# A change to a kernel

A Trainium2 kernel in raw Bass. Each change is traced through the code before it is run; then its result is given, and at the end why.

## The inputs

From the reference program:

~~~python
kernel_name = 'mk_xattn_ffn_d1_seqx_r8_32c9e2'
~~~

The reference program's inputs, by name, type and shape:

~~~text
x: float32 [8, 256, 128]
ctx_1024: float32 [8, 64, 128]
L0_xattn_Wq: float32 [128, 128]
L0_xattn_bq: float32 [128]
L0_xattn_Wk: float32 [128, 128]
L0_xattn_bk: float32 [128]
L0_xattn_Wv: float32 [128, 128]
L0_xattn_bv: float32 [128]
L0_xattn_Wo: float32 [128, 128]
L0_xattn_bo: float32 [128]
L0_ffn_norm1_w: float32 [128]
L0_ffn_norm2_w: float32 [128]
L0_ffn_Wq: float32 [128, 128]
L0_ffn_Wdkv: float32 [64, 128]
L0_ffn_Wuk: float32 [128, 64]
L0_ffn_Wuv: float32 [128, 64]
L0_ffn_Wo: float32 [128, 128]
L0_ffn_ln_g: float32 [64]
L0_ffn_ln_b: float32 [64]
L0_ffn_gate_w: float32 [4, 128]
L0_ffn_gate_b: float32 [4]
L0_ffn_W1: float32 [4, 512, 128]
L0_ffn_b1: float32 [4, 512]
L0_ffn_W2: float32 [4, 128, 512]
L0_ffn_b2: float32 [4, 128]
~~~

## The kernel

This version passes the check below. Parts that the changes do not touch are left out, as marked.

~~~python
from contextlib import ExitStack
import concourse.bass as bass
import numpy as np
from concourse import mybir
F32 = mybir.dt.float32
F16 = mybir.dt.float16
BF16 = mybir.dt.bfloat16
I32 = mybir.dt.int32
ALU = mybir.AluOpType
ACT = mybir.ActivationFunctionType
AX_X = mybir.AxisListType.X
P = 128
B, T, D = 8, 256, 128
S = 64
TT = T // P
NT = B * TT
PAIRS = B // 2
LN_EPS, RMS_EPS = 1e-5, 1e-6
TOPK = 11
WARM = 8
GAIN = 64.0
LOWEST = -3.0e38
WKT, WVT, WQB, WO, BKV, CTX, BO = 0, 128, 256, 385, 513, 515, 1027
PACK1 = BO + D
H, DH, L = 16, 8, 64
SCALE = float(DH) ** -0.5
SROWS = 4 * DH + 1
RING = 4
CHUNK = 2 * (T + P)
UNITS = H // 2
MAXU = 3 * H // 4
WQ, WQR, WDKV, WOF, N1, N2, ROPE = 0, 128, 256, 320, 448, 449, 450
WUK, WUKR, WUV, LNG, LNB = 962, 1090, 1218, 1346, 1347
PACK2 = 1348
E, HID = 4, 512
HK = HID // P
REGION = TT * B + 1
SLOTS = NT + E - 1
RING3 = 4
ROW = 2 * D + 1
NOWHERE = 2 * NT * P
W1, TOKEN, B1, W2 = 0, 2048, 2065, 2081
PACK3 = W2
GATE, N2ROW, GB, RANK, EDGE, SLOT, SLOTP, B2 = 0, 512, 640, 644, 648, 712, 731, 750
PACK4 = B2 + E * D
def build(nc, x, pack1, dft_x, dft_k, inv, pack2, pack3, pack4, sorted_rows, out):
    with ExitStack() as ctx:
        def sb(name, shape, dt=F32):
            return ctx.enter_context(nc.sbuf_tensor(name, shape, dt))
        def sem(name):
            return ctx.enter_context(nc.semaphore(name))
        PS = ctx.enter_context(nc.psum_tensor("PS", [P, 8, 512], F32))
        X = sb("X", [P, NT, D])
        XB = sb("XB", [P, NT, D])
        XN = sb("XN", [P, NT, D])
# ... lines 56 to 78 left out
        def tiles(a, par, g):
            return a[:].rearrange("p (g a c h) d -> p g c a (h d)", a=2, c=2, h=TT)[:, g, par]
# ... lines 81 to 102 left out
        vst = sb("vst", [P, 2, TT, H, P])
# ... lines 104 to 111 left out
        EX = [PS[:, 2 * n:2 * n + 2, :].rearrange("p a b -> p (a b)") for n in range(2)]
        AV = PS[:, 6, :]
        def blocks(a, first):
            return bass.AP(a.tensor, a.offset + first, [list(a.ap[0]), [P * H // 2, 2 * TT], [P + DH, H // 2], [1, DH]])
        MISC = PS[:, 7, :]
        def tile_of(a, b, t=0, n=1):
            return a[:].rearrange("p n d -> p (n d)")[:, bass.ds(b * T + t * P, n * P)]
        ones_ok, ones_in = sem("ones_ok"), sem("ones_in")
        settled = sem("settled")
        w3 = sb("w3", [P, PACK3])
        w4 = sb("w4", [P, PACK4])
        tri = sb("tri", [P, P], BF16)
        onesb = sb("onesb", [P, P], BF16)
        blank = sb("blank", [P, ROW])
        rows = sb("rows", [P, 2, TT, ROW])
        sq = sb("sq", [P, TT, P], BF16)
        ssq = sb("ssq", [P, TT])
        sqe = sb("sqe", [P, TT])
        rr = sb("rr", [P, TT])
        dot = sb("dot", [P, TT, E, D], BF16)
        logit = sb("logit", [P, TT, E])
        lead = sb("lead", [P, TT, 1])
        tied = sb("tied", [P, TT, E])
        hit = sb("hit", [P, TT, E], BF16)
        cum = sb("cum", [P, E], BF16)
        place = sb("place", [P, TT, E])
        pos = sb("pos", [P, 2, TT], I32)
        pad_at = sb("pad_at", [1, E], I32)
        full = sb("full", [1, E, NT])
        count = sb("count", [1, E])
        ends = sb("ends", [1, E])
        beyond = sb("beyond", [1, SLOTS, E])
        skip = sb("skip", [1, SLOTS, E])
        shift = sb("shift", [1, E])
        base = sb("base", [1, SLOTS])
        chosen = sb("chosen", [1, SLOTS])
        slot_row = sb("slot_row", [1, SLOTS], I32)
        slot_b = sb("slot_b", [1, SLOTS], I32)
        slot_h = sb("slot_h", [1, SLOTS], I32)
        w1h = [sb(f"w1h{c}", [P, E * P], F16) for c in range(HK)]
        w1l = [sb(f"w1l{c}", [P, E * P], F16) for c in range(HK)]
        second = [sb(f"second{c}", [P, E * D]) for c in range(HK)]
        yh = sb("yh", [P, 2, P], F16)
        yl = sb("yl", [P, 2, P], F16)
        late, used = vst[:].rearrange("p a t h c -> p (a t h c)"), 0
        def view(*shape):
            nonlocal used
            n = int(np.prod(shape))
            used += n
            names = "abc"[:len(shape)]
            dims = {c: m for c, m in zip(names, shape)}
            return late[:, used - n:used].rearrange(f"p ({' '.join(names)}) -> p {' '.join(names)}", **dims)
        srt = view(RING3, ROW)
        hT3, res, fin = view(2, HK, P), view(2, D), view(2, D)
        where = sb("where", [P, 2], I32)
        w3_in, w3_ok, w4_in, w4_ok, blank_ok = (sem(n) for n in ("w3_in", "w3_ok", "w4_in", "w4_ok", "blank_ok"))
        ssq_ok, sqe_ok, rr_ok, xs_ok, rows_ok, logit_ok, choice, hit_ok, place_pe, place_ok, pos_ok, cum_ok = (
            sem(n) for n in ("ssq_ok", "sqe_ok", "rr_ok", "xs_ok", "rows_ok", "logit_ok", "choice", "hit_ok",
                             "place_pe", "place_ok", "pos_ok", "cum_ok"))
        sent, pad_in = [sem("sent0"), sem("sent1")], sem("pad_in")
        total_pe, table, slots_ok = sem("total_pe"), sem("table"), sem("slots_ok")
        srt_in = [sem(f"srt_in{k}") for k in range(RING3)]
        yT_pe, yh_ok, yl_ok, hid_pe, out_pe, res_ok, where_ok, fin_ok, w1_halves = (sem(n) for n in (
            "yT_pe", "yh_ok", "yl_ok", "hid_pe", "out_pe", "res_ok", "where_ok", "fin_ok", "w1_halves"))
        second_in = sem("second_in")
        relu_ok = [sem("relu_ok0"), sem("relu_ok1")]
        put = [sem("put0"), sem("put1")]
        w2_in, ids, w2_ok = sem("w2_in"), sem("ids"), sem("w2_ok")
        a_stats, a_aggr, a_eps, a_rstd, hs_ok, xn1_ok = (sem(n) for n in (
            "a_stats", "a_aggr", "a_eps", "a_rstd", "hs_ok", "xn1_ok"))
        prep_pe, hT_sb, q_tmp, q_sum, q_hi, q_ok = (sem(n) for n in (
            "prep_pe", "hT_sb", "q_tmp", "q_sum", "q_hi", "q_ok"))
        lat_sb, l_stats, l_aggr, l_eps, l_rstd, latn_ok, latT_sb = (sem(n) for n in (
            "lat_sb", "l_stats", "l_aggr", "l_eps", "l_rstd", "latn_ok", "latT_sb"))
        k_tmp, k_sum, k_hi, k_ok, v_sb = (sem(n) for n in ("k_tmp", "k_sum", "k_hi", "k_ok", "v_sb"))
        stack_in, m_in = sem("stack_in"), [sem("m_in0"), sem("m_in1")]
        max_pe, max_ok, m_pe, m_neg = sem("max_pe"), sem("max_ok"), sem("m_pe"), sem("m_neg")
        sc_pe, exp_ok, mask_ok, av_pe = sem("sc_pe"), sem("exp_ok"), sem("mask_ok"), sem("av_pe")
        rec_ok, attn_ok, fin_pe, x2_ok, vst_ok = (sem(n) for n in (
            "rec_ok", "attn_ok", "fin_pe", "x2_ok", "vst_ok"))
        av_sb, nbias_ok = sem("av_sb"), sem("nbias_ok")
        x_in = [sem(f"x_in{c}") for c in range(4)]
        w1_in, fx_in, fk_in, iv_in = sem("w1_in"), sem("fx_in"), sem("fk_in"), sem("iv_in")
        stats_a, stats_b, var_eps, rstd_ok, xn_ok, xb_ok = (sem(n) for n in (
            "stats_a", "stats_b", "var_eps", "rstd_ok", "xn_ok", "xb_ok"))
        consts, bias_rows = sem("consts"), sem("bias_rows")
        fold_pe, fold_sb, kqv_pe, kqv_sb = sem("fold_pe"), sem("fold_sb"), sem("kqv_pe"), sem("kqv_sb")
        kdft_pe, kdft_sb, xdft_pe, prod_ok, cross_ok = (sem(n) for n in (
            "kdft_pe", "kdft_sb", "xdft_pe", "prod_ok", "cross_ok"))
        mean_pe, topk, mean_exp_in, mean_exp, soft_ok, x1_pe, x1_ok = (sem(n) for n in (
            "mean_pe", "topk", "mean_exp_in", "mean_exp", "soft_ok", "x1_pe", "x1_ok"))
        circ_in = [sem(f"circ_in{b}") for b in range(B)]
        block = ctx.enter_context(nc.Block())
        def table_of(eng, table, first, n, most):
            return nc.values_load_multi_w_load_instructions(
                table[0:1, bass.ds(first, n)], engines=[eng.engine], min_val=0, max_val=most,
                skip_runtime_bounds_check_because="the table's entries are made from counts of tokens")[1]
        def hidden_tile(c):
            return w3[:, W1:W1 + E * HID].rearrange("p (e c k) -> p e c k", e=E, c=HK)[:, :, c]
        def by_expert(a):
            return a[:].rearrange("p (e k) -> p e k", e=E)
        def group(q, ahead):
            return RING3 + ahead if not isinstance(q, int) or q == 0 else SLOTS % RING3
        def later(s, n):
            return not isinstance(s, int) or s + n < SLOTS
        def has(b):
            return not isinstance(b, int) or 0 <= b < B
        def steps(eng, first, last):
            for i in range(first, 2):
                yield i, i % 2
            with eng.Fori(1, 3) as pair:
                yield 2 * pair, 0
                yield 2 * pair + 1, 1
            for i in range(6, last + 1):
                yield i, i % 2
        def slots(eng):
            for k in range(RING3):
                yield 0, k
            with eng.Fori(1, SLOTS // RING3) as q:
                for k in range(RING3):
                    yield q, k
            for k in range(SLOTS % RING3):
                yield SLOTS // RING3, k
        def early(i):
            return isinstance(i, int) and i < 0
        def wait(eng, s, value):
            if not isinstance(value, int) or value > 0:
                eng.wait_ge(s, value)
        def settle(eng, b):
            if not isinstance(b, int):
                eng.sem_inc(settled, 1)
        def stack(sp, b, par):
            wait(sp, sc_pe, UNITS * (b - 1))
            settle(sp, b)
            for n, done, dst in ((0, q_ok, qs), (1, k_ok, ks)):
                sp.wait_ge(done, b + 1)
                settle(sp, b)
                for c in range(4):
                    part = c // 2 if n == 0 else c % 2
                    sp.dma_start(dst[DH * c:DH * c + DH, par, :, :], parts[:, n, part, :]).then_inc(stack_in, 16)
        def m_row(sp, b, par, half):
            sp.wait_ge(m_neg, 2 * b + half + 1)
            settle(sp, b)
            wait(sp, sc_pe, UNITS * (b - 1))
            settle(sp, b)
            sp.dma_start(qs[4 * DH:SROWS, par, 8 * half:8 * half + 8, :], mneg[:, half, :]).then_inc(m_in[half], 16)
        def pad(eng, half):
            eng.wait_ge(slots_ok, 1)
            for at in table_of(eng, pad_at, half * E // 2, E // 2, (REGION * E - 1) * P):
                eng.dma_start(sorted_rows[bass.ds(at, P)], blank[:]).then_inc(pad_in, 16)
        @block.sync
        def _(sp):
# ... lines 264 to 275 left out
            for n in range(E - 1):
                at = (REGION * E + n) * P
                sp.dma_start(sorted_rows[at:at + P], blank[:]).then_inc(pad_in, 16)
            for i, par in steps(sp, -2, 8):
                if has(i + 1):
# ... lines 281 to 290 left out
            for q, k in slots(sp):
                s = RING3 * q + k
                at = sp.value_load(slot_row[0:1, bass.ds(s, 1)], min_val=0, max_val=(REGION * E + E - 2) * P)
                if not isinstance(q, int) or q:
                    sp.wait_ge(yT_pe, s - RING3 + 1)
                    sp.wait_ge(res_ok, s - RING3 + 1)
                    sp.wait_ge(where_ok, s - RING3 + 1)
                sp.dma_start(srt[:, k, :], sorted_rows[bass.ds(at, P)]).then_inc(srt_in[k], 16)
            for n in range(2):
                sp.wait_ge(put[n], 16 * ((SLOTS + 1 - n) // 2))
        def negate(act, b, half):
            act.wait_ge(m_pe, 2 * b + half + 1)
            wait(act, m_in[half], 16 * b)
            act.activation(mneg[:, half, :], MISC[0:H // 2, 0:T], ACT.Copy, scale=-1.0).then_inc(m_neg, 1)
        def high_half(act, b, n, total, high):
            act.wait_ge(total, b + 1)
            wait(act, stack_in, 128 * b)
            act.activation(parts[:, n, 0, :], qk[:], ACT.Copy).then_inc(high, 1)
        def scaled(act, b):
            act.wait_ge(nbias_ok, b + 1)
            wait(act, prep_pe, 6 * b - 5)
            settle(act, b)
            for t in range(TT):
                act.activation(hs[:, t, :], tile_of(X, b, t), ACT.Identity, bias=nbias[:, 1, t:t + 1],
                               scale=ars[:, 1, t:t + 1]).then_inc(hs_ok, 1)
# ... lines 316 to 335 left out
        def _(act):
# ... lines 337 to 341 left out
            for c in range(HK):
                act.dma_start(second[c][:], pack3[:, W2 + E * D * c:W2 + E * D * (c + 1)]).then_inc(second_in, 16)
            act.dma_start(w4[:], bass.AP(pack4.tensor, pack4.offset, [[0, P], [1, PACK4]])).then_inc(w4_in, 16)
            for n in range(4):
                act.wait_ge(kdft_pe, n + 1)
# ... lines 347 to 406 left out
            def high_features(s, par):
                act.wait_ge(yT_pe, s + 1)
                wait(act, hid_pe, 2 * s - 2)
                act.activation(yh[:, par, :], PS[:, 0, 0:P], ACT.Copy).then_inc(yh_ok, 1)
            def relus(s, par, at):
                act.wait_ge(hid_pe, 2 * s + 1)
                wait(act, out_pe, s - 1)
                settle(act, s)
                for c in range(HK // 2):
                    act.activation(hT3[:, par, c], PS[:, 1 + 2 * par, P * c:P * c + P], ACT.Relu,
                                   bias=w3[:, B1:B1 + E * HK][:, bass.ds(at, HK)][:, c:c + 1]).then_inc(relu_ok[0], 1)
            act.wait_ge(slots_ok, 4)
            columns = table_of(act, slot_h, 0, 1, HK * (E - 1))
# ... lines 420 to 430 left out
        def mask(pool, n, u):
            p = probs[:, u % RING, :]
            pool.wait_ge(exp_ok, n + 1)
            settle(pool, n)
            for blocks in (p[:, 0:2 * T].rearrange("p (h q) -> p h q", h=2)[:, :, 0:P],
                           p[:, 2 * T:CHUNK].rearrange("p (h q) -> p h q", h=2)):
                pool.affine_select(out=blocks, in_=blocks, compare_op=ALU.is_ge, fill=0.0, base=0,
                                   pattern=[[0, 2], [1, P]], channel_multiplier=-1).then_inc(mask_ok, 1)
        @block.gpsimd
        def _(pool):
# ... lines 441 to 456 left out
            for c in range(4):
                pool.wait_ge(stats_b, 4 * (c + 1))
                pool.tensor_scalar(rstd[:, 4 * c:4 * c + 4, 0:1], mv[:, 4 * c:4 * c + 4, 1:2], 1e-5, None,
                                   ALU.add).then_inc(var_eps, 1)
                pool.wait_ge(var_eps, c + 1)
                pool.tensor_tensor(rstd[:, 4 * c:4 * c + 4, 1:2], rstd[:, 4 * c:4 * c + 4, 0:1],
                                   half[:, 0:4].rearrange("p (a b) -> p a b", b=1), ALU.pow).then_inc(rstd_ok, 1)
            pool.wait_ge(w1_in, 16)
            for c in range(4):
                pool.wait_ge(x_in[c], 16)
                for t in range(4 * c, 4 * c + 4):
                    pool.tensor_tensor(XB[:, t, :], X[:, t, :], w1[:, BO:BO + D], ALU.add).then_inc(xb_ok, 1)
            pool.memset(tri[:], 1.0).then_inc(w4_ok, 1)
            pool.memset(onesb[:], 1.0).then_inc(w4_ok, 1)
# ... lines 471 to 477 left out
            pool.wait_ge(w3_in, 16)
            pool.tensor_copy(blank[:, 2 * D:ROW], w3[:, TOKEN + NT:TOKEN + NT + 1]).then_inc(blank_ok, 1)
            pool.tensor_scalar(w3[:, W1:W1 + E * HID], w3[:, W1:W1 + E * HID], w2[:, N2:N2 + 1], GAIN,
                               ALU.mult, ALU.mult).then_inc(w3_ok, 1)
            pool.tensor_scalar(w3[:, B1:B1 + E * HK], w3[:, B1:B1 + E * HK], GAIN, None, ALU.mult).then_inc(w3_ok, 1)
            pool.wait_ge(w4_in, 16)
            gate = w4[:, GATE:GATE + E * D].rearrange("p (e d) -> p e d", e=E)
            pool.tensor_tensor(gate, gate, w4[:, N2ROW:N2ROW + D].rearrange("p (e d) -> p e d", e=1).broadcast_to(
                [P, E, D]), ALU.mult).then_inc(w4_ok, 1)
            for c in range(HK):
                pool.wait_ge(w1_halves, HK + c)
                pool.tensor_tensor(by_expert(w1l[c]), hidden_tile(c), by_expert(w1h[c]), ALU.subtract).then_inc(
                    w1_halves, 1)
            for i, par in steps(pool, -2, 9):
                for u in range(UNITS):
                    if has(i):
                        mask(pool, UNITS * i + u, u)
                    if (u == 0 and has(i + 2) and not (early(i) and has(i + 1))) or (u == 3 and early(i) and not has(i + 1)):
                        b = i + 2 if u == 0 else i + 3
                        pool.wait_ge(a_aggr, TT * (b + 1))
                        wait(pool, hs_ok, TT * b)
                        wait(pool, xn1_ok, TT * b)
                        settle(pool, b)
                        pool.tensor_scalar(aeps[:, 0, :], amv[:, :, 1], LN_EPS, None, ALU.add).then_inc(a_eps, 1)
                        pool.tensor_scalar(aeps[:, 1, :], amv[:, :, 1], 1.0 + RMS_EPS, LN_EPS * RMS_EPS,
                                           ALU.mult, ALU.add).then_inc(a_eps, 1)
                        pool.wait_ge(a_eps, 2 * b + 2)
                        pool.tensor_tensor(ars[:], aeps[:], half[:, 0:2 * TT].rearrange("p (a b) -> p a b", b=TT),
                                           ALU.pow).then_inc(a_rstd, 1)
                    if u == 4 and has(i + 2):
                        b = i + 2
                        pool.wait_ge(l_aggr, TT * (b + 1))
                        wait(pool, latn_ok, TT * b)
                        settle(pool, b)
                        pool.tensor_scalar(leps[:], lmv[:, :, 1], LN_EPS, None, ALU.add).then_inc(l_eps, 1)
                        pool.wait_ge(l_eps, b + 1)
                        pool.tensor_tensor(lrs[:], leps[:], half[:, 0:TT], ALU.pow).then_inc(l_rstd, 1)
                    if u == (7 if has(i) else 0) and has(i - 1):
                        b = i - 1
                        pool.wait_ge(ssq_ok, TT * b + TT)
                        wait(pool, rr_ok, b)
                        settle(pool, b)
                        pool.tensor_scalar(sqe[:], ssq[:], 1.0 / D, RMS_EPS, ALU.mult, ALU.add).then_inc(sqe_ok, 1)
                        pool.wait_ge(sqe_ok, b + 1)
                        wait(pool, rows_ok, TT * b)
                        settle(pool, b)
                        pool.tensor_tensor(rr[:], sqe[:], half[:, 0:TT], ALU.pow).then_inc(rr_ok, 1)
                    if u == (7 if has(i) else 0) and has(i - 1):
                        b, n = i - 1, 1 - par
                        pool.wait_ge(x2_ok, b + 1)
                        wait(pool, sent[n], 16 * (b - n))
                        settle(pool, b)
                        for t in range(TT):
                            pool.tensor_tensor(rows[:, n, t, D:2 * D], tile_of(X, b, t), tile_of(XN, b, t),
                                               ALU.add).then_inc(xs_ok, 1)
                        pool.tensor_copy(rows[:, n, :, 2 * D], w3[:, bass.ds(TT * b + TOKEN, TT)]).then_inc(xs_ok, 1)
                    if u == (6 if has(i) else 4) and has(i - 2):
                        b = i - 2
                        pool.wait_ge(pos_ok, b + 1)
                        pool.wait_ge(xs_ok, (TT + 1) * (b + 1))
                        settle(pool, b)
                        for t in range(TT):
                            pool.indirect_dma_start(sorted_rows, bass.IndirectOffsetOnAxis(ap=pos[:, par, t:t + 1], axis=0),
                                                    rows[:, par, t, :], None).then_inc(sent[par], 16)
            pool.wait_ge(slots_ok, 4)
            def residual(q, k):
                s, par = RING3 * q + k, k % 2
                at = pool.value_load(slot_b[0:1, bass.ds(s, 1)], min_val=0, max_val=D * (E - 1))
                pool.wait_ge(srt_in[k], 16 * (q + 1))
                wait(pool, fin_ok, s - 1)
                settle(pool, s)
                pool.tensor_tensor(res[:, par, :], srt[:, k, D:2 * D], w4[:, B2:B2 + E * D][:, bass.ds(at, D)],
                                   ALU.add).then_inc(res_ok, 1)
            residual(0, 0)
            for q, k in slots(pool):
                s, par = RING3 * q + k, k % 2
                if not isinstance(s, int) or s + 1 < SLOTS:
                    residual(q + (k + 1) // RING3, (k + 1) % RING3)
                pool.wait_ge(fin_ok, s + 1)
                settle(pool, s)
                pool.indirect_dma_start(out.rearrange("b t d -> (b t) d"),
                                        bass.IndirectOffsetOnAxis(ap=where[:, par:par + 1], axis=0), fin[:, par, :],
                                        None, bounds_check=NT * P - 1, oob_is_err=False).then_inc(put[par], 16)
        def scores(pe, b, par, u):
            n = UNITS * b + u
            if u == 0:
                pe.wait_ge(m_in[0], 16 * (b + 1))
            if u == 4:
                pe.wait_ge(m_in[1], 16 * (b + 1))
            wait(pe, exp_ok, n - 1)
            for j in range(2):
                pe.matmul(EX[u % 2][:, T * j:T * j + T], ks[:, par, 2 * u + j, 0:P],
                          qs[:, par, 2 * u + j, :], start=True, stop=True)
            for j in range(2):
                ins = pe.matmul(EX[u % 2][:, 2 * T + P * j:2 * T + P * j + P], ks[:, par, 2 * u + j, P:T],
                                qs[:, par, 2 * u + j, P:T], start=True, stop=True)
            ins.then_inc(sc_pe, 1)
        def weigh(pe, b, par, u):
            n = UNITS * b + u
            pe.wait_ge(mask_ok, 2 * n + 2)
            if u == 0:
                wait(pe, av_sb, b)
                pe.wait_ge(v_sb, b + 1)
            for j in range(2):
                h = 2 * u + j
                out = AV[:, T * (h // 8):T * (h // 8) + T]
                pe.matmul(out, vst[:, par, 0, h, :], probs[:, u % RING, T * j:T * j + T], start=(h % 8 == 0),
                          stop=False, skip_group_check=True)
                ins = pe.matmul(out[:, P:T], vst[:, par, 1, h, :], probs[:, u % RING, 2 * T + P * j:2 * T + P * j + P],
                                start=False, stop=(h % 8 == 7), skip_group_check=True)
            ins.then_inc(av_pe, 1)
        def maxima(pe, b, par, v):
            n = MAXU * b + v
            if v == 0:
                pe.wait_ge(stack_in, 128 * (b + 1))
            wait(pe, max_ok, n - 1)
            bank = PS[:, 4 + v % 2, :]
            g, r = v // 3, v % 3
            rows = 4 * DH
            if r < 2:
                for j in range(2):
                    h = 4 * g + 2 * r + j
                    pe.matmul(bank[:, T * j:T * j + T], qs[0:rows, par, h, P:T], ks[0:rows, par, h, :],
                              start=(j == 0), stop=False, skip_group_check=True)
                ins = pe.matmul(bank.rearrange("p (h k) -> p h k", h=2)[:, :, P:T], identb[:], causal[:, 0:2, :],
                                start=False, stop=True, skip_group_check=True)
            else:
                for j in range(4):
                    h = 4 * g + j
# ... lines 607 to 611 left out
        def turn_maxima(pe, b, par, half):
# ... lines 613 to 617 left out
            elif has(b + 1):
                pe.wait_ge(k_tmp, b + 2)
            else:
                pe.wait_ge(m_neg, 2 * b + 1)
            for t in range(TT):
                ins = pe.transpose(MISC[0:H // 2, P * t:P * t + P], mx[:, par, t, 8 * half:8 * half + 8], ident[:])
            ins.then_inc(m_pe, 1)
        def finish(pe, b):
# ... lines 626 to 630 left out
            elif has(b + 1):
                pe.wait_ge(m_neg, 2 * b + 4)
            else:
                pe.wait_ge(place_ok, b - 1)
            for t in range(TT):
# ... lines 636 to 653 left out
        def values(pe, b):
            pe.wait_ge(k_tmp, b + 1)
            wait(pe, m_neg, 2 * b)
            for t in range(TT):
                ins = pe.matmul(MISC[:, P * t:P * t + P], latT[:, P * t:P * t + P], w2[0:L, WUV:WUV + P],
                                start=True, stop=True)
            ins.then_inc(prep_pe, 1)
# ... lines 661 to 696 left out
        def _(pe):
# ... lines 698 to 784 left out
            def turn_rows(q, k):
                s = RING3 * q + k
                pe.wait_ge(srt_in[k], 16 * (q + 1))
                wait(pe, yl_ok, s)
                pe.transpose(PS[:, 0, 0:P], srt[:, k, 0:D], ident[:]).then_inc(yT_pe, 1)
            def hidden(s, par, c, at):
                o = PS[:, 1 + 2 * par + c // 2, P * (c % 2):P * (c % 2) + P]
                high, low = w1h[c][:, bass.ds(at, P)], w1l[c][:, bass.ds(at, P)]
                pe.matmul(o, high, yh[:, par, :], start=True, stop=False)
                pe.matmul(o, high, yl[:, par, :], start=False, stop=False)
                ins = pe.matmul(o, low, yh[:, par, :], start=False, stop=True)
                if c % 2:
                    ins.then_inc(hid_pe, 1)
            pe.wait_ge(slots_ok, 4)
            pe.wait_ge(w1_halves, 2 * HK)
            pe.wait_ge(second_in, 16 * HK)
            weights = table_of(pe, slot_b, 0, 2, D * (E - 1))
            for s in range(3):
# ... lines 803 to 807 left out
            for q, k in slots(pe):
# ... lines 809 to 812 left out
                pe.wait_ge(relu_ok[1], 2 * s + 2)
                wait(pe, fin_ok, s - 1)
                if later(s, 2):
                    pe.wait_ge(yl_ok, s + 3)
# ... lines 817 to 825 left out
        def norm(dve, c):
            dve.wait_ge(rstd_ok, c + 1)
            for t in range(4 * c, 4 * c + 4):
                dve.tensor_scalar(XN[:, t, :], X[:, t, :], mv[:, t, 0:1], rstd[:, t, 1:2],
                                  ALU.subtract, ALU.mult).then_inc(xn_ok, 1)
        def rotate(dve, b, filled, tmp, total):
            dve.wait_ge(prep_pe, filled)
            dve.tensor_tensor(rope[:], MISC, w2[:, ROPE:ROPE + 512], ALU.mult).then_inc(tmp, 1)
            dve.wait_ge(tmp, b + 1)
            dve.tensor_tensor(qk[:], rope[:, 0:T], rope[:, T:2 * T], ALU.add).then_inc(total, 1)
            dve.wait_ge(total, b + 1)
        def low_half(dve, b, n, high, done):
            wait(dve, stack_in, 128 * b)
            dve.wait_ge(high, b + 1)
            dve.tensor_tensor(parts[:, n, 1, :], qk[:], parts[:, n, 0, :], ALU.subtract).then_inc(done, 1)
        def prep_dve(dve, b, u):
# ... lines 842 to 848 left out
            if u == 1:
# ... lines 850 to 852 left out
                dve.scalar_tensor_tensor(out=nbias[:], in0=amv[:, :, 0:1].rearrange("p t a -> p a t").broadcast_to(
                    [P, 2, TT]), scalar=-1.0, in1=ars[:], op0=ALU.mult, op1=ALU.mult).then_inc(nbias_ok, 1)
            if u == 4:
                dve.wait_ge(lat_sb, b + 1)
# ... lines 857 to 864 left out
            if u == 5:
                dve.wait_ge(l_rstd, b + 1)
                for t in range(TT):
                    dve.tensor_scalar(latn[:, t, :], lat[:, t, :], lmv[:, t, 0:1], lrs[:, t:t + 1],
                                      ALU.subtract, ALU.mult).then_inc(latn_ok, 1)
            if u == 7:
                rotate(dve, b, 6 * b + 5, k_tmp, k_sum)
        def normalize(dve, b, parts_of):
            for c in parts_of:
                dve.wait_ge(av_sb, b + 1)
                dve.reciprocal(rec[:, P * c:P * c + P], avs[P // 2:P, P * c:P * c + P]).then_inc(rec_ok, 1)
            for c in parts_of:
                dve.wait_ge(rec_ok, 4 * b + c + 1)
                wait(dve, fin_pe, b)
                n, at = c // 2, P * (c % 2)
                dve.tensor_tensor(attnT[64 * n:64 * n + 64, at:at + P], avs[0:P // 2, P * c:P * c + P],
                                  rec[:, P * c:P * c + P], ALU.mult).then_inc(attn_ok, 1)
        def row_max(dve, b, par, v):
            dve.wait_ge(max_pe, MAXU * b + v + 1)
            bank = PS[:, 4 + v % 2, :]
            g, r = v // 3, v % 3
            if r < 2:
                dve.tensor_reduce(mx[:, par, 1, 4 * g + 2 * r:4 * g + 2 * r + 2],
                                  bank.rearrange("p (h k) -> p h k", h=2), AX_X, ALU.max).then_inc(max_ok, 1)
            else:
                dve.tensor_reduce(mx[:, par, 0, 4 * g:4 * g + 4],
                                  bank.rearrange("p (h k) -> p h k", h=4), AX_X, ALU.max).then_inc(max_ok, 1)
        def score(dve, b, par):
            dve.wait_ge(rows_ok, TT * b + TT)
            for t in range(TT):
                for e in range(E):
                    dve.scalar_tensor_tensor(out=dot[:, t, e], in0=rows[:, par, t, 0:D], scalar=1.0,
                                             in1=w4[:, GATE + D * e:GATE + D * e + D], op0=ALU.mult, op1=ALU.mult,
                                             accum_out=logit[:, t, e:e + 1]).then_inc(logit_ok, 1)
        def choose(dve, b):
            row = lambda at: w4[:, at:at + E].rearrange("p (t e) -> p t e", t=1).broadcast_to([P, TT, E])
            dve.wait_ge(logit_ok, TT * E * (b + 1))
            dve.tensor_tensor(logit[:], logit[:], row(GB), ALU.add).then_inc(choice, 1)
            dve.wait_ge(choice, 5 * b + 1)
            dve.tensor_reduce(lead[:], logit[:], AX_X, ALU.max).then_inc(choice, 1)
            dve.wait_ge(choice, 5 * b + 2)
            dve.tensor_tensor(tied[:], logit[:], lead[:].broadcast_to([P, TT, E]), ALU.is_equal).then_inc(choice, 1)
            dve.wait_ge(choice, 5 * b + 3)
            dve.tensor_tensor(tied[:], tied[:], row(RANK), ALU.mult).then_inc(choice, 1)
            dve.wait_ge(choice, 5 * b + 4)
            dve.tensor_reduce(lead[:], tied[:], AX_X, ALU.max).then_inc(choice, 1)
# ... lines 911 to 913 left out
        def rank(dve, b, par):
            dve.wait_ge(place_pe, b + 1)
            dve.tensor_tensor(place[:], MISC[:, 0:TT * E].rearrange("p (t e) -> p t e", t=TT), hit[:],
                              ALU.mult).then_inc(place_ok, 1)
            dve.wait_ge(hit_ok, b + 1)
            for t in range(TT):
                wait(dve, cum_ok, TT * b + t)
                dve.tensor_tensor(cum[:], cum[:], hit[:, t, :], ALU.add).then_inc(cum_ok, 1)
            dve.wait_ge(place_ok, b + 1)
            with nc.allow_low_precision(reason="row numbers are whole"):
                dve.tensor_reduce(pos[:, par, :].rearrange("p (t e) -> p t e", e=1), place[:], AX_X,
                                  ALU.add).then_inc(pos_ok, 1)
        @block.vector
        def _(dve):
            for c in range(4):
# ... lines 929 to 941 left out
                if c == 1:
# ... lines 943 to 946 left out
                    for n in range(PAIRS):
                        dve.wait_ge(kqv_pe, n + 1)
                        dve.tensor_tensor(kqv[:, n, :], PS[:, n, 0:257], biasbc[:], ALU.add).then_inc(kqv_sb, 1)
                if c > 1:
                    norm(dve, c - 1)
# ... lines 952 to 957 left out
            for n in range(4):
                dve.wait_ge(xdft_pe, n + 1)
                dve.wait_ge(kdft_sb, n + 1)
                dve.tensor_tensor(prod[:, n, :], PS[:, n, :], kd[:, n, :], ALU.mult).then_inc(prod_ok, 1)
                dve.wait_ge(prod_ok, n + 1)
                dve.tensor_reduce(cross[:, n % 2, :, n // 2:n // 2 + 1], prod[:, n, :].rearrange("p (a b) -> p a b", b=P),
                                  AX_X, ALU.add).then_inc(cross_ok, 1)
            dve.wait_ge(w2_in, 16)
            dve.tensor_scalar(w2[:, WQ:WDKV + L], w2[:, WQ:WDKV + L], w2[:, N1:N1 + 1], None,
                              ALU.mult).then_inc(w2_ok, 1)
            dve.wait_ge(ids, 3)
            dve.tensor_copy(identb[:], ident[:]).then_inc(w2_ok, 1)
# ... lines 970 to 974 left out
            dve.wait_ge(topk, 3)
            dve.tensor_scalar(tot[:, 0:1], top[:, 0:1], -1.0, None, ALU.mult).then_inc(topk, 1)
            dve.match_replace(work[:, 0, :], top[:, 0:8], mean[:], LOWEST).then_inc(topk, 1)
            dve.wait_ge(topk, 5)
# ... lines 979 to 985 left out
            dve.scalar_tensor_tensor(out=work[:, 0, :], in0=work[:, 0, :], scalar=0.99 * LOWEST, in1=work[:, 1, :],
                                     op0=ALU.is_le, op1=ALU.mult, accum_out=tot[:, 1:2]).then_inc(topk, 1)
            dve.wait_ge(topk, 9)
            dve.reciprocal(tot[:, 2:3], tot[:, 1:2]).then_inc(topk, 1)
            dve.wait_ge(topk, 10)
            dve.tensor_scalar(soft[:].rearrange("p (a b) -> p a b", a=2), work[:, 0:1, :].broadcast_to([B, 2, T]),
                              tot[:, 2:3], None, ALU.mult).then_inc(soft_ok, 1)
            dve.wait_ge(xb_ok, NT)
            for n in range(4):
                par, g = n % 2, n // 2
                dve.wait_ge(x1_pe, 4 * g + 3 + par)
                dve.tensor_tensor(tiles(X, par, g), PS[:, 2 * par + g, :].rearrange("p (a d) -> p a d", d=T),
                                  tiles(XB, par, g), ALU.add).then_inc(x1_ok, 1)
                if n == 0:
                    dve.wait_ge(x1_ok, 1)
# ... lines 1001 to 1005 left out
            for i, par in steps(dve, -2, 9):
                for u in range(UNITS):
                    if u == (5 if has(i) else 1) and has(i - 1):
                        b = i - 1
                        dve.wait_ge(fin_pe, b + 1)
                        dve.wait_ge(xn1_ok, TT * (b + 1))
                        dve.tensor_tensor(tile_of(XN, b, 0, TT), MISC[:, 0:T], tile_of(XN, b, 0, TT),
                                          ALU.add).then_inc(x2_ok, 1)
                    if has(i + 2) and u == 0 and not early(i):
                        prep_dve(dve, i + 2, 0)
                    if has(i - 1) and not has(i) and u == 0:
                        normalize(dve, i - 1, range(4))
                    if u == 0 and has(i - 2):
                        score(dve, i - 2, par)
                    if u == (0 if has(i) else 2) and has(i - 2):
                        choose(dve, i - 2)
                    if has(i + 2) and u == 1 and not early(i):
                        prep_dve(dve, i + 2, 1)
                    if u == 3 and has(i + 3) and not has(i + 1):
                        prep_dve(dve, i + 3, 0)
                    if has(i - 1) and has(i) and 1 <= u <= 4:
                        normalize(dve, i - 1, [u - 1])
                    if has(i + 2) and u >= 2:
                        prep_dve(dve, i + 2, u)
                    if u == 6 and has(i + 3) and not has(i + 1):
                        prep_dve(dve, i + 3, 1)
                    if u == (5 if has(i) else 3) and has(i - 2):
                        rank(dve, i - 2, par)
                    if u == 7 and has(i + 2) and not has(i):
                        low_half(dve, i + 2, 1, k_hi, k_ok)
                    if u >= 2 and has(i + 1):
# ... lines 1037 to 1043 left out
            flat_of = lambda a: a.rearrange("p (e n) -> p e n", n=1)
            edges = w4[0:1, EDGE:EDGE + E * NT].rearrange("p (e n) -> p e n", e=E)
            dve.tensor_tensor(full[:], flat_of(MISC[0:1, 0:E]).broadcast_to([1, E, NT]), edges,
                              ALU.is_gt).then_inc(table, 1)
            dve.tensor_copy(pad_at[:], MISC[0:1, 0:E]).then_inc(slots_ok, 1)
            dve.wait_ge(table, 1)
            dve.tensor_reduce(flat_of(count[:]), full[:], AX_X, ALU.add).then_inc(table, 1)
            dve.wait_ge(table, 2)
            dve.tensor_scalar(shift[:], count[:], -1.0, float(REGION), ALU.mult, ALU.add).then_inc(table, 1)
            dve.tensor_copy(ends[:, 0:1], count[:, 0:1]).then_inc(table, 1)
            for e in range(1, E):
                dve.wait_ge(table, 3 + e)
                dve.tensor_tensor(ends[:, e:e + 1], ends[:, e - 1:e], count[:, e:e + 1], ALU.add).then_inc(table, 1)
            dve.wait_ge(table, 3 + E)
            slot = w4[0:1, SLOT:SLOT + SLOTS]
            across = lambda a: a.rearrange("p (n e) -> p n e", n=1).broadcast_to([1, SLOTS, E])
            dve.tensor_tensor(beyond[:], slot.rearrange("p (n e) -> p n e", e=1).broadcast_to([1, SLOTS, E]),
                              across(ends[:]), ALU.is_ge).then_inc(table, 1)
            dve.wait_ge(table, 4 + E)
            dve.tensor_tensor(skip[:], beyond[:], across(shift[:]), ALU.mult).then_inc(table, 1)
            dve.tensor_reduce(chosen[:].rearrange("p (n e) -> p n e", e=1), beyond[:, :, 0:E - 1], AX_X,
                              ALU.add).then_inc(table, 1)
            dve.wait_ge(table, 5 + E)
            dve.tensor_reduce(base[:].rearrange("p (n e) -> p n e", e=1), skip[:], AX_X, ALU.add).then_inc(table, 1)
            dve.wait_ge(table, 6 + E)
            dve.tensor_scalar(slot_b[:], chosen[:], float(D), None, ALU.mult).then_inc(slots_ok, 1)
            dve.tensor_scalar(slot_h[:], chosen[:], float(HK), None, ALU.mult).then_inc(slots_ok, 1)
            dve.wait_ge(table, 7 + E)
            dve.scalar_tensor_tensor(out=slot_row[:], in0=base[:], scalar=float(P), in1=w4[0:1, SLOTP:SLOTP + SLOTS],
                                     op0=ALU.mult, op1=ALU.add).then_inc(slots_ok, 1)
            def low_features(s, par):
                dve.wait_ge(yh_ok, s + 1)
                wait(dve, hid_pe, 2 * s - 2)
                dve.tensor_tensor(yl[:, par, :], PS[:, 0, 0:P], yh[:, par, :], ALU.subtract).then_inc(yl_ok, 1)
            def relus(s, par, at):
                dve.wait_ge(hid_pe, 2 * s + 2)
                wait(dve, out_pe, s - 1)
                for c in range(HK // 2, HK):
                    dve.tensor_scalar(hT3[:, par, c], PS[:, 2 + 2 * par, P * (c % 2):P * (c % 2) + P],
                                      w3[:, B1:B1 + E * HK][:, bass.ds(at, HK)][:, c:c + 1], 0.0, ALU.add,
                                      ALU.max).then_inc(relu_ok[1], 1)
            dve.wait_ge(slots_ok, 4)
            columns = table_of(dve, slot_h, 0, 1, HK * (E - 1))
            for s in range(3):
                low_features(s, s % 2)
            relus(0, 0, columns[0])
            for q, k in slots(dve):
                s, par = RING3 * q + k, k % 2
                if k == 0:
                    columns = table_of(dve, slot_h, RING3 * q, group(q, 1), HK * (E - 1))
                if later(s, 1):
                    relus(s + 1, 1 - par, columns[k + 1])
                if later(s, 3):
                    low_features(s + 3, 1 - par)
                dve.wait_ge(srt_in[k], 16 * (q + 1))
                wait(dve, put[par], 32 * q + 16 * (k // 2))
                dve.tensor_copy(where[:, par:par + 1], srt[:, k, 2 * D:ROW]).then_inc(where_ok, 1)
                dve.wait_ge(out_pe, s + 1)
                dve.wait_ge(res_ok, s + 1)
                dve.scalar_tensor_tensor(out=fin[:, par, :], in0=PS[:, 5 + par, 0:D], scalar=1.0 / GAIN,
                                         in1=res[:, par, :], op0=ALU.mult, op1=ALU.add).then_inc(fin_ok, 1)
def fourier():
    t, f = np.arange(T), np.arange(T // 2)
    w = 2 * np.pi / T
    forth = np.concatenate([np.cos(w * np.outer(t, f)), np.cos(np.pi * t)[:, None],
                            -np.sin(w * np.outer(t, f[1:]))], 1)
    delay = (-t) % T
    back = np.concatenate([2 * np.cos(w * np.outer(f, delay)), np.cos(np.pi * delay)[None],
                           2 * np.sin(w * np.outer(f[1:], delay))], 0)
    back[0] = 1
    back /= T * D
    tiles = lambda a: np.ascontiguousarray(a.reshape(TT, P, T).transpose(1, 0, 2).astype(np.float32))
    short = forth[S - 1::-1]
    return tiles(forth), np.concatenate([short, short]).astype(np.float32), tiles(back)
def rotation():
    half = DH // 2
    freq = (1.0 / 10000.0 ** (np.arange(half, dtype=np.float32) / np.float32(half))).astype(np.float32)
    ang = (np.arange(T, dtype=np.float32)[:, None] * freq[None]).astype(np.float32)
    cos, sin = np.cos(ang), np.sin(ang)
    return (np.repeat(np.concatenate([cos, cos], 1).T, H, 0), np.repeat(np.concatenate([-sin, sin], 1).T, H, 0))
def kernel(**inputs):
    import concourse.bacc as bacc
    from concourse.bass_utils import run_bass_kernel_spmd
    a = {k: np.asarray(v) for k, v in inputs.items()}
    xa = lambda n: a["L0_xattn_" + n]
    ff = lambda n: a["L0_ffn_" + n]
    ctx_t = a["ctx_1024"][:, ::-1, :].reshape(PAIRS, 2 * S, D).transpose(2, 0, 1).reshape(D, PAIRS * 2 * S)
    pack1 = np.concatenate([xa("Wk").T, xa("Wv").T, xa("Wq").T, xa("bq")[:, None], xa("Wo"), xa("bk")[:, None],
                            xa("bv")[:, None], ctx_t, np.broadcast_to(xa("bo"), (P, D))], 1)
    rows = np.arange(D).reshape(H, DH)
    by_feature, partner = rows.T.reshape(D), np.roll(rows, DH // 2, axis=1).T.reshape(D)
    low = np.concatenate([ff("Wuk")[by_feature].T, ff("Wuk")[partner].T, ff("Wuv").T, ff("ln_g")[:, None],
                          ff("ln_b")[:, None]], 1)
    low = np.concatenate([low, low])
    pack2 = np.concatenate([ff("Wq")[by_feature].T, ff("Wq")[partner].T, ff("Wdkv").T, ff("Wo").T,
                            ff("norm1_w")[:, None], ff("norm2_w")[:, None], *rotation(), low], 1)
    w1 = ff("W1").transpose(2, 0, 1).reshape(D, E * HID)
    w2 = ff("W2").transpose(2, 0, 1).reshape(HK, P, E, D).transpose(1, 0, 2, 3).reshape(P, HK * E * D)
    tokens = (P * np.arange(NT)[None] + np.arange(P)[:, None]).astype(np.float32)
    b1 = ff("b1").reshape(E * HK, P).T
    pack3 = np.concatenate([w1, tokens, NOWHERE + np.arange(P, dtype=np.float32)[:, None], b1, w2], 1)
    edges = P * (REGION * np.arange(E)[:, None] + np.arange(NT)[None])
    constants = [E - np.arange(E), edges.ravel(), np.arange(SLOTS), P * np.arange(SLOTS)]
    pack4 = np.concatenate([ff("gate_w").ravel(), ff("norm2_w"), ff("gate_b"),
                            *(c.astype(np.float32) for c in constants), ff("b2").ravel()])[None]
# ... lines 1149 to 1153 left out
    aps = {k: nc.dram_tensor(k, v.shape, mybir.dt.from_np(v.dtype), kind="ExternalInput").ap()
           for k, v in arrays.items()}
    out = nc.dram_tensor("out", (B, T, D), F32, kind="ExternalOutput").ap()
    sorted_rows = nc.dram_tensor("sorted_rows", ((REGION * E + E - 1) * P, ROW), F32, kind="Internal").ap()
    build(nc, sorted_rows=sorted_rows, out=out, **aps)
    res = run_bass_kernel_spmd(nc, [arrays], core_ids=[0])
    return res.results[0]["out"]
~~~

## The check

Each version is built for the chip and then run in the instruction-level simulator with its race detector on. The run must end, and the outputs must be finite and agree with the reference within bounds. A version can fail by a data race, a semaphore race, a deadlock, NaN or inf, wrong values, a read of memory that it has not written, or a refusal by the build. The simulator fills memory that was never written with NaN and refuses most reads of bytes that still belong to an earlier tile.

## Change 1, to the kernel above

~~~diff
--- before.py
+++ after.py
@@ -162,8 +162,8 @@
             dims = {c: m for c, m in zip(names, shape)}
             return late[:, used - n:used].rearrange(f"p ({' '.join(names)}) -> p {' '.join(names)}", **dims)
         srt = view(RING3, ROW)
-        hT3, res, fin = view(2, HK, P), view(2, D), view(2, D)
-        where = sb("where", [P, 2], I32)
+        hT3, res, fin = view(2, HK, P), view(RING3, D), view(2, D)
+        where = sb("where", [P, RING3], I32)
         w3_in, w3_ok, w4_in, w4_ok, blank_ok = (sem(n) for n in ("w3_in", "w3_ok", "w4_in", "w4_ok", "blank_ok"))
         ssq_ok, sqe_ok, rr_ok, xs_ok, rows_ok, logit_ok, choice, hit_ok, place_pe, place_ok, pos_ok, cum_ok = (
             sem(n) for n in ("ssq_ok", "sqe_ok", "rr_ok", "xs_ok", "rows_ok", "logit_ok", "choice", "hit_ok",
@@ -541,22 +541,23 @@
                                                     rows[:, par, t, :], None).then_inc(sent[par], 16)
             pool.wait_ge(slots_ok, 4)
             def residual(q, k):
-                s, par = RING3 * q + k, k % 2
+                s = RING3 * q + k
                 at = pool.value_load(slot_b[0:1, bass.ds(s, 1)], min_val=0, max_val=D * (E - 1))
                 pool.wait_ge(srt_in[k], 16 * (q + 1))
-                wait(pool, fin_ok, s - 1)
+                wait(pool, fin_ok, s - RING3 + 1)
                 settle(pool, s)
-                pool.tensor_tensor(res[:, par, :], srt[:, k, D:2 * D], w4[:, B2:B2 + E * D][:, bass.ds(at, D)],
+                pool.tensor_tensor(res[:, k, :], srt[:, k, D:2 * D], w4[:, B2:B2 + E * D][:, bass.ds(at, D)],
                                    ALU.add).then_inc(res_ok, 1)
             residual(0, 0)
+            residual(0, 1)
             for q, k in slots(pool):
                 s, par = RING3 * q + k, k % 2
-                if not isinstance(s, int) or s + 1 < SLOTS:
-                    residual(q + (k + 1) // RING3, (k + 1) % RING3)
+                if later(s, 2):
+                    residual(q + (k + 2) // RING3, (k + 2) % RING3)
                 pool.wait_ge(fin_ok, s + 1)
                 settle(pool, s)
                 pool.indirect_dma_start(out.rearrange("b t d -> (b t) d"),
-                                        bass.IndirectOffsetOnAxis(ap=where[:, par:par + 1], axis=0), fin[:, par, :],
+                                        bass.IndirectOffsetOnAxis(ap=where[:, k:k + 1], axis=0), fin[:, par, :],
                                         None, bounds_check=NT * P - 1, oob_is_err=False).then_inc(put[par], 16)
         def scores(pe, b, par, u):
             n = UNITS * b + u
@@ -1084,8 +1085,14 @@
                                       ALU.max).then_inc(relu_ok[1], 1)
             dve.wait_ge(slots_ok, 4)
             columns = table_of(dve, slot_h, 0, 1, HK * (E - 1))
+            def numbers(q, k):
+                dve.wait_ge(srt_in[k], 16 * (q + 1))
+                wait(dve, put[k % 2], 32 * q - 16 + 16 * (k // 2) if not isinstance(q, int) or q else 0)
+                dve.tensor_copy(where[:, k:k + 1], srt[:, k, 2 * D:ROW]).then_inc(where_ok, 1)
             for s in range(3):
                 low_features(s, s % 2)
+            numbers(0, 0)
+            numbers(0, 1)
             relus(0, 0, columns[0])
             for q, k in slots(dve):
                 s, par = RING3 * q + k, k % 2
@@ -1095,13 +1102,12 @@
                     relus(s + 1, 1 - par, columns[k + 1])
                 if later(s, 3):
                     low_features(s + 3, 1 - par)
-                dve.wait_ge(srt_in[k], 16 * (q + 1))
-                wait(dve, put[par], 32 * q + 16 * (k // 2))
-                dve.tensor_copy(where[:, par:par + 1], srt[:, k, 2 * D:ROW]).then_inc(where_ok, 1)
+                if later(s, 2):
+                    numbers(q + (k + 2) // RING3, (k + 2) % RING3)
                 dve.wait_ge(out_pe, s + 1)
                 dve.wait_ge(res_ok, s + 1)
                 dve.scalar_tensor_tensor(out=fin[:, par, :], in0=PS[:, 5 + par, 0:D], scalar=1.0 / GAIN,
-                                         in1=res[:, par, :], op0=ALU.mult, op1=ALU.add).then_inc(fin_ok, 1)
+                                         in1=res[:, k, :], op0=ALU.mult, op1=ALU.add).then_inc(fin_ok, 1)
 def fourier():
     t, f = np.arange(T), np.arange(T // 2)
     w = 2 * np.pi / T
~~~

### Trace

1. Hunks in order.
 - Allocation: `res` grows from `view(2, D)` to `view(RING3, D)`, `fin` stays `view(2, D)` at a later offset of `late`, and `where` goes from 2 to 4 columns.
 - Pool `residual`: writes `res[:, k, :]`, and waits `fin_ok` at `s - RING3 + 1`.
 - Pool loop: `residual(0, 1)` is added before the loop, the look-ahead becomes two slots under `later(s, 2)`, and the scatter indexes with `where[:, k:k + 1]`.
 - DVE prologue: new `numbers(q, k)` waits `srt_in[k]` and `put[k % 2]`, then writes `where[:, k]`. It is called for slots 0 and 1.
 - DVE loop: the three lines with the `srt_in` wait, the `put[par]` wait and the copy are removed. `numbers` for slot s+2 replaces them under `later(s, 2)`. `fin` reads `res[:, k, :]`.

2. Constants and space. NT = 16, E = 4, so SLOTS = 19 and RING3 = 4. `slots` yields q = 0 with k 0..3, a loop with q = 1..3, then q = 4 with k = 0..2, that is slots 16, 17, 18. `late` has 2*2*16*128 = 8192 floats per partition. The views use 4*257 + 1024 + 512 + 256 = 2820, so they fit. `where` grows by 8 bytes.

3. Does `res[:, k]` get overwritten early? `residual` for slot s waits `fin_ok` ≥ s-3, which means slots 0..s-4 are finished. Slot s-4 was the previous reader of column k. For s = 4 the wait is 1, for s = 18 it is 15. Slots 0..3 need no wait, since `wait` skips non-positive integers. DVE reads `res[:, k]` after `res_ok` ≥ s+1, and `res_ok` is counted in slot order on Pool: 0, 1, then s+2 at step s. The last call is at s = 16, for slot 18. At 17 and 18 `later` is false. All 19 slots are covered, so this column is ordered.

4. Does every slot get its `where`? Prologue: slots 0 and 1. Step 0 gives `numbers(0, 2)`, step 1 `numbers(0, 3)`, step 2 `numbers(1, 0)`. In the loop with q = 3, k = 3 the call is `numbers(4, 1)`, slot 17. Step 16 gives `numbers(4, 2)`, slot 18. Pool's scatter of slot s waits `fin_ok` ≥ s+1, and that increment comes from a DVE instruction after the copy of slot s, two steps later in the stream. The Trainium skill describes ScalarE and VectorE queues as strict FIFO, so the copy precedes that increment.

5. Is `where[:, k]` free when it is rewritten? The old reader is the scatter of slot s-4, which increments `put[k % 2]`. Scatters of that parity through s-4 number 2q - 1 + k//2, and the wait is `32 * q - 16 + 16 * (k // 2)`, which is 16 times that. Slot 4 waits 16 (scatter 0). Slot 17 waits 128 - 16 + 0 = 112, which is 7 odd scatters, 1 through 13. Slot 18 waits 128 - 16 + 16 = 128, 8 even scatters, 0 through 14. The counts are right for `where`.

6. The removed wait also had a second use. The old `wait(dve, put[par], 32 * q + 16 * (k // 2))` at slot s required 2q + k//2 scatters of that parity, that is through s-2. The scatter of s-2 reads `fin[:, par, :]`, and `fin` still has two columns. What orders the write of `fin[:, par]` at slot s after that scatter's read now?
 In a step with `later(s, 2)`, `numbers` for slot s+2 waits for the scatters through (s+2)-4 = s-2 of the same parity, and stands before the `fin` write. At s = 2: `numbers(1, 0)` waits `put[0]` ≥ 16, scatter 0. At s = 9 (q = 2, k = 1): `numbers(2, 3)` waits `put[1]` ≥ 64 - 16 + 16 = 64, scatters 1, 3, 5, 7. At s = 16: `numbers(4, 2)` waits 128, scatters through 14. These steps are covered.

7. The last two steps. At s = 17, `later(17, 2)` tests 19 < 19 and is false, so no `numbers` and no `put` wait runs. The `fin` write at s = 17 goes to `fin[:, 1, :]`, whose previous reader is scatter 15. The largest `put[1]` value DVE has awaited is 112, from `numbers(4, 1)` at step 15, which covers only scatters through 13. At s = 18, `fin[:, 0, :]` was read by scatter 16, while DVE awaited only 128, through 14.

8. Is there another path from completion of scatter 15 to the write at 17? The write waits `out_pe` ≥ 18 and `res_ok` ≥ 18. `residual` of slot 17 runs on Pool at step 15, before scatter 15 is even issued, so `res_ok` gives nothing. PE's printed waits are on `srt_in`, `yl_ok`, `relu_ok`, `fin_ok` and the like, none on `put`; part of its loop is left out. The only other printed `put` wait is SP's final one, for 16 * 10 and 16 * 9, which holds back no DVE instruction. `fin_ok` ≥ 16 lets Pool issue scatter 15, but it does not say that the DMA has read its source. The DMA guidance in the Trainium skill gives the completion semaphore as the ordering available. So the read of `fin[:, 1]` by scatter 15 and the write at slot 17 are unordered, and likewise 16 against 18.

9. Remaining places. Shared `put` semaphores: with the wait gone, scatters 15 and 17 can be in flight together, but the only later wait on `put[1]` is the total 144, which needs every increment. `numbers(4, 2)` awaits 128 before scatter 16 can be issued, since fin 16 comes after it. No partial count can satisfy a wait falsely.
 Deadlock: `numbers` for s+2 needs load s+2, which needs `res_ok`, `where_ok` and `yT_pe` for slot s-2. Those copies and sums were issued at step s-4. `low_features` of s+3 already requires load s+3, which needs slot s-1, handled at step s-3. Scatter s-2 needs only fin s-2, and `residual` of slot s before it. No cycle appears.

10. Weighing. The wider `res` and `where` rings are counted correctly, and the steady loop is protected by the wait inside `numbers`. The guard on `fin` disappears in the last two slots, 17 and 18, where the source of an unfinished scatter can be overwritten. No printed line orders the pair, so a race detector should report it on `fin`. If the bytes change in time wrong values could follow, but the unordered access is met first. Forecast: a data race.

Verdict before the run: it fails with a data race (chance of passing: 6 in 100).

### Result

The version failed with a data race.

~~~text
RaceCondition: Single-core race (core 0)
WRITE(vst) without proper synchronization with prior op READ(vst) that updates put1 to 128, but this WRITE only waited on put1 >= 112. The prior op is SDMA packets on SWDGE queue 0 (qPoolDynamic) engines 0,1,2,3,4,5,6,7,8,9,10,11,12,13,14,15 (#31 on engine 0).
Prior Instruction I-2184 :  PL DMACopy out=[dt.float32@out_set:[[128, 2048], [1, 128]]] in=[dt.float32@vst_set+2692:[[8192, 128], [1, 128]], dt.int32@where_set+3:[[4, 128], [1, 1]], R[Pool_val_2047_2182]] queue=qPoolDynamic mode=Copy oob_is_err=False cce_op=AluOpType.bypass single_packet=False ant_dge_precooked=False  update:S[put1]+=16
Current Instruction I-5688 : DVE TensorScalarPtr wait:S[res_ok]>=18 out=[dt.float32@vst_set+2692:[[8192, 128], [1, 128]]] in=[dt.float32@PS_set+3072:[[4096, 128], [1, 128]], 0.015625, dt.float32@vst_set+2180:[[8192, 128], [1, 128]]] op0=AluOpType.mult reverse0=False op1=AluOpType.add reverse1=False apply_transpose=False is_tensor_scalar_addr=False is_scalar_tensor_tensor=True is_tensor_tensor_scan=False negate_second_output=False  update:S[fin_ok]++1
~~~

## Trying a fix

Step 7 found it: the read is scatter 15's `fin[:, 1, :]`, which raises `put1` to 128; the `fin` write with `res_ok` ≥ 18 is slot 17, covered only by 112. Slot 18 has the same gap: 128 awaited, 144 needed. Both lack the removed wait.

~~~diff
--- before.py
+++ after.py
@@ -1105,4 +1105,6 @@
                 if later(s, 2):
                     numbers(q + (k + 2) // RING3, (k + 2) % RING3)
+                else:
+                    wait(dve, put[par], 32 * q + 16 * (k // 2))
                 dve.wait_ge(out_pe, s + 1)
                 dve.wait_ge(res_ok, s + 1)
~~~

Slot 17 now waits `put[1]` ≥ 128 and slot 18 waits `put[0]` ≥ 144, so scatters 15 and 16 finish before their `fin` columns are rewritten. Scatters 17 and 18 follow those waits through `fin_ok`, so no uncounted increment interferes. Neither awaited scatter needs a later `fin`, so no cycle appears. Storage and the look-ahead are unchanged. The remaining risk is a hidden second fault in the earlier slots; their counts check out. Chance of passing: 93 in 100.

The patched version passed the check.

The pass confirms that, in the simulator, the added `else` wait cures the fault; the version was not run on a chip. Slot 18's half was not tested alone. It gives up the freedom of the last two `fin` writes to run beside scatters 15 and 16, which two columns do not allow anyway. The wider rings and the look-ahead stay. The same wait just before every `fin` write would also serve, redundantly while `later(s, 2)` holds.

## Why change 1 failed

The deciding rule comes from the Trainium skill and the message: a later write by a compute engine to a DMA's source has to be ordered after the DMA's read, for example by a wait for its completion semaphore; the wait that let the DMA be issued does not do it. Before the change, the `put[par]` wait at each slot's own step stood ahead of the `fin` write and protected that column as well as `where`. If a scatter on a chip reads late, it can send slot 17's rows to slot 15's tokens.

The trace in hindsight. The cause was the reported one. Steps 6 and 7 decided it, by recovering the second duty of the removed wait and recounting the last two slots.

Step 4 is false in "two steps later in the stream": slots 0 and 1 are copied in the prologue and finished at steps 0 and 1; the copy still comes first. Step 9 slips in the same way: the copies and sums of slots 0 and 1 are issued in the prologue, not "at step s-4" or "at step s-3". They come earlier still, so its finding of no cycle stands.

Step 8 leaned on a partly left-out PE loop; the message settles that no path supplied the missing order to the reported write. Scatter 16 against slot 18 follows from the printed counts but was never reported, as the message names only put1. The patched version waits at both slots.

To carry over. When a wait moves into look-ahead work for a later slot, list every buffer the old wait protected and check the final slots where the look-ahead is skipped: a ring left at its old depth can lose its guard there, unless another wait covers it.
